# A change to a kernel

A Trainium2 kernel in raw Bass. Each change is traced through the code before it is run; then its result is given, and at the end why.

## The inputs

From the reference program:

~~~python
kernel_name = 'mk_cond_seq_d2_seqx_r2_78c132'
~~~

The reference program's inputs, by name, type and shape:

~~~text
x: float32 [4, 1024, 512]
cond_1024: float32 [4, 512]
L0_cond_ada_w: float32 [512, 3072]
L0_cond_ada_b: float32 [3072]
L0_cond_ssm_w1: float32 [512, 512]
L0_cond_ssm_b1: float32 [512]
L0_cond_ssm_w2: float32 [512, 512]
L0_cond_ssm_b2: float32 [512]
L0_cond_ff_w1: float32 [512, 1024]
L0_cond_ff_b1: float32 [1024]
L0_cond_ff_w2: float32 [1024, 512]
L0_cond_ff_b2: float32 [512]
L1_cond_ln_g: float32 [512]
L1_cond_ln_b: float32 [512]
L1_cond_Wg: float32 [512, 512]
L1_cond_bg: float32 [512]
L1_cond_Wb: float32 [512, 512]
L1_cond_bb: float32 [512]
L1_cond_Wqkv: float32 [1536, 512]
L1_cond_bqkv: float32 [1536]
L1_cond_Wp: float32 [512, 512]
L1_cond_bp: float32 [512]
L1_cond_W1: float32 [2048, 512]
L1_cond_b1: float32 [2048]
L1_cond_W2: float32 [512, 2048]
L1_cond_b2: float32 [512]
~~~

## The kernel

This version passes the check below. Parts that the changes do not touch are left out, as marked.

~~~python
from contextlib import ExitStack
import concourse.bass as bass
from concourse import mybir
P = 128
B, N, D = 4, 1024, 512
T = B * N
FF = 2 * D
H, HD = 16, 32
KT = D // P
FT = FF // P
CH = 512
NCH = T // CH
TT = CH // P
G = B * KT
HG = P // HD
KC = N // P
QH = N // CH
RING = 3
# ... lines 19 to 34 left out
HI, LO = 0, 1
TERMS = ((HI, HI), (HI, LO), (LO, HI))
# ... lines 37 to 40 left out
def split_product(pe, out, stationary, moving, start, stop):
    for n, (a, b) in enumerate(TERMS):
        last = pe.matmul(out, stationary(a), moving(b), start=start and n == 0, stop=stop and n == len(TERMS) - 1)
    return last
# ... lines 45 to 48 left out
def early(nc, *specs):
    with ExitStack() as ctx:
        return [ctx.enter_context(nc.sbuf_tensor(*spec)) for spec in specs]
def load_stack(eng, sh, qs, ks, g, slot):
    for row, part in enumerate((HI, LO, HI)):
        src = sh.qk_d[1, part, g].rearrange("(j d) n -> d j n", d=HD)
        eng.dma_start(ks[HD * row:HD * (row + 1), slot].bitcast(F32), src).then_inc(sh.stack_loaded[slot], 16)
    for half in range(QH):
        for row, part in enumerate((HI, HI, LO)):
            src = sh.qk_d[0, part, g, :, half * CH:(half + 1) * CH].rearrange("(j d) n -> d j n", d=HD)
            eng.dma_start(qs[HD * row:HD * (row + 1), slot, half].bitcast(F32), src).then_inc(sh.stack_loaded[slot], 16)
def load_attended(eng, sh, s):
    for k in range(KT):
        eng.dma_start(sh.projection_a[s % A_RING][:, k].bitcast(F32),
                      sh.at_d[KT * (s // QH) + k, s % QH]).then_inc(sh.a_loaded[s % A_RING], 16)
def load_residual(eng, sh, s):
    eng.dma_start(sh.projection_x[s % A_RING], sh.x2_d[s * CH:(s + 1) * CH].rearrange("(t p) d -> p t d", p=P)).then_inc(sh.x_loaded[s % A_RING], 16)
# ... lines 66 to 78 stand in the diff
        ins.then_inc(sh.p_done, 1)
def split_in_place(eng, sh, n):
    return eng.tensor_tensor(sh.w0[:, LO, n, :], sh.w0_raw[:, LO, n, :], sh.w0[:, HI, n, :].bitcast(F32), ALU.subtract)
def raw_weight(sh, weights, n):
    return sh.w0_raw[:, LO, n, :].rearrange("p (k n) -> p k n", n=weights[n].shape[-1])
def setup_stage(nc, sh, x_in, cond_t, ada_w, wg_t, wb_t, row_bias, lngb, colpack, neg_mask, ident_in, weights):
    with ExitStack() as ctx:
        def sb(name, shape, dt=F32):
            return ctx.enter_context(nc.sbuf_tensor(name, shape, dt))
        def sem(name):
            return ctx.enter_context(nc.semaphore(name))
        SLOTS = 4
# ... lines 91 to 121 left out
        ps = sh.ps
# ... lines 123 to 136 left out
        def _(act):
# ... lines 138 to 140 left out
            act.dma_start(sh.cols[:], colpack).then_inc(consts_loaded, 16)
# ... lines 142 to 144 left out
            act.dma_start(sh.ident[:], ident_in).then_inc(consts_loaded, 16)
# ... lines 146 to 148 left out
            for n in range(2):
                act.wait_ge(raw_loaded[n], 16)
                nc.scalar.copy(sh.w0[:, HI, n, :], sh.w0_raw[:, LO, n, :]).then_inc(w_hi, 1)
        @block.tensor
        def _(pe):
            def turn_rows():
# ... lines 155 to 157 left out
                for i, row in enumerate(TURNED):
                    for k in range(KT):
                        at = (i * KT + k) * B
                        last = pe.transpose(ps[0][:, at:at + B], rows[:, row, k * P:(k + 1) * P], sh.ident[0:B, 0:B])
                last.then_inc(turned_ready, 1)
            pe.wait_ge(cond_loaded, 16)
            for n, row in enumerate(ROW_ORDER):
# ... lines 165 to 170 left out
                for k in range(KT):
                    last = pe.matmul(ps[n][0:B, :], act_t[:, k, :], mod_w[:, n % SLOTS, k, :], start=k == 0, stop=k == KT - 1)
                last.then_inc(row_ps_ready, 1)
        @block.vector
        def _(dve):
# ... lines 176 to 179 left out
            nc.vector.scalar_tensor_tensor(sh.bias_rows[:], br_hi[:].bitcast(F32), mask2[:, 0:1], br_raw[:], ALU.mult, ALU.add)
# ... lines 181 to 187 left out
            for t in range(TT):
                nc.vector.tensor_scalar(sh.xn1[:, t, :], sh.xa[:, t, :], mv[:, t, 0:1], rstd[:, t:t + 1],
                                        ALU.subtract, ALU.mult).then_inc(xn_ready, 1)
            for n, row in enumerate(ROW_ORDER):
# ... lines 192 to 197 left out
                nc.vector.scalar_tensor_tensor(rows[:, row, :], ps[n][0:B, :], one, rows[:, row, :], ALU.add, ALU.add).then_inc(rows_ready, 1)
                if row in (GATE_MSA, GATE_MLP):
                    bias = BIAS_MSA if row == GATE_MSA else BIAS_MLP
                    dve.wait_ge(rows_ready, n + 1)
                    nc.vector.tensor_tensor(rows[:, bias, :], rows[:, bias, :], rows[:, row, :], ALU.mult).then_inc(bias_gated, 1)
                if n == 1:
                    dve.wait_ge(rows_ready, 2)
                    nc.vector.tensor_tensor(rows[:, SLN_S, :], rows[:, GAMMA, :], lngb4[:, 0, :], ALU.mult).then_inc(gb_step, 1)
                    nc.vector.tensor_tensor(rows[:, SLN_T, :], rows[:, GAMMA, :], lngb4[:, 1, :], ALU.mult).then_inc(gb_step, 1)
                    dve.wait_ge(gb_step, 2)
                    nc.vector.tensor_tensor(rows[:, SLN_T, :], rows[:, SLN_T, :], rows[:, BETA, :], ALU.add).then_inc(gb_step, 1)
            dve.wait_ge(turned_ready, 1)
            nc.vector.tensor_copy(sh.mod[:].rearrange("p a k b -> p (a k b)"), ps[0][:, 0:len(TURNED) * KT * B]).then_inc(mod_ready, 1)
        @block.gpsimd
        def _(pool):
# ... lines 213 to 217 left out
            nc.gpsimd.tensor_tensor(ve[:], mv[:, :, 1], sh.eps[:, 0], ALU.add).then_inc(ve_ready, 1)
# ... lines 219 to 221 left out
            for row in SPREAD_ORDER:
                if row in ROW_ORDER:
                    pool.wait_ge(rows_ready, ROW_ORDER.index(row) + 1)
                elif row in (BIAS_MSA, BIAS_MLP):
# ... lines 226 to 231 left out
def l0_stage(nc, sh, x_in, weights, wqkv):
    with ExitStack() as ctx:
        def sb(name, shape, dt=F32):
            return ctx.enter_context(nc.sbuf_tensor(name, shape, dt))
        def sem(name):
            return ctx.enter_context(nc.semaphore(name))
# ... lines 238 to 255 left out
        turned = [sem("l0_t1_done"), sem("l0_t2_done")]
# ... lines 257 to 277 left out
        ps = sh.ps
# ... lines 279 to 295 left out
        def _(sp):
# ... lines 297 to 311 left out
            def store(s, slot):
                if isinstance(s, int) and s == NCH - 1:
                    for t in range(TT):
                        sp.wait_ge(x2_ready, TT * s + t + 1)
                        sp.dma_start(x2_v[s][:, t], x1[:, slot, t]).then_inc(x1_free, 16)
                    return
                sp.wait_ge(x2_ready, TT * (s + 1))
                sp.dma_start(x2_v[s], x1[:, slot]).then_inc(x1_free, 16)
# ... lines 320 to 342 left out
        def _(pe):
            def turn(which, s, half):
                for t in range(TT):
# ... lines 346 to 349 left out
                    for k in range(KT):
                        last = pe.transpose(half[k][:, t * P:(t + 1) * P], xn[which][:, t, k * P:(k + 1) * P], sh.ident[:])
                    last.then_inc(turned[which], 1)
            def to_features(w, src, n_in, ms, half, done):
                for n, m in enumerate(ms):
                    for k in range(n_in):
                        last = split_product(pe, half[n][:], lambda a: w[a][:, k, m * P:(m + 1) * P],
                                             lambda a: src[:, a, k, :], k == 0, k == n_in - 1)
                    last.then_inc(done, 1)
            def to_tokens(w, src, n_in, half, ready_from, done, between=None):
                def add(t, k):
# ... lines 361 to 370 left out
                for t in range(TT):
                    add(t, n_in - 2)
                    add(t, n_in - 1).then_inc(done, 1)
            def second_ff(s, half, at=U_F1, between=None):
                pe.wait_ge(gt_full, uses(s, at) + TT)
# ... lines 376 to 422 left out
        def _(act):
# ... lines 424 to 438 left out
            def step(s, parity, b, b_next, last):
                lo, hi = banks(parity, 0), banks(parity, 1)
                gelu(ACT.Gelu, l1_done, s, U_L1, range(KT), C_B1, lo)
                if isinstance(s, int) and s == 0:
                    for n in range(2, 6):
                        act.wait_ge(ff_loaded[n - 2], 16)
                        nc.scalar.copy(sh.w0[:, HI, n, :], sh.w0_raw[:, LO, n, :]).then_inc(ff_hi, 1)
# ... lines 446 to 456 left out
            for c in range(3):
                act.wait_ge(qkv_loaded[c], 16)
                nc.scalar.copy(sh.w0[:, HI, c, :], sh.w0_raw[:, LO, c, :]).then_inc(qkv_hi, 1)
        @block.vector
        def _(dve):
            def hi_parts(u0, n, dst):
                for i in range(n):
                    dve.wait_ge(gt_full, u0 + i + 1)
                    nc.vector.tensor_copy(dst[:, HI, i, :], gt[:, i % 2, :]).then_inc(gt_hi, 1)
# ... lines 466 to 472 left out
            def ln_apply(which, s, src, dst=None):
                dst = xn[which] if dst is None else dst
                dve.wait_ge(rstd_ready[which], s + which)
                for t in range(TT):
                    if which == 1 and not (isinstance(s, int) and s == 0):
                        dve.wait_ge(turned[which], TT * (s - 1) + t + 1)
                    nc.vector.tensor_scalar(dst[:, t, :], src[:, t, :], mv[:, which, t, 0:1], rstd[:, which, t:t + 1],
                                            ALU.subtract, ALU.mult).then_inc(xn_ready[which], 1)
            def residual(which, s, half, src, dst, done, ready):
                for t in range(TT):
                    dve.wait_ge(done, TT * s + t + 1)
                    dve.wait_ge(biased[which], TT * s + t + 1)
                    nc.vector.tensor_tensor(half[t][:], half[t][:], gate[:, which, :], ALU.mult).then_inc(gated[which], 1)
                    dve.wait_ge(gated[which], TT * s + t + 1)
                    nc.vector.tensor_tensor(dst[:, t, :], half[t][:], src[:, t, :], ALU.add).then_inc(ready, 1)
# ... lines 488 to 530 left out
        def _(pool):
            def lo_parts(u0, n, dst):
                for i in range(n):
                    pool.wait_ge(gt_hi, u0 + i + 1)
                    nc.gpsimd.tensor_tensor(dst[:, LO, i, :], gt[:, i % 2, :], dst[:, HI, i, :].bitcast(F32),
                                            ALU.subtract).then_inc(gt_lo, 1)
            def inv_std(which, s, eps=0):
                s = s - (1 - which)
                pool.wait_ge(mv_ready[which], TT * (s + 1))
                nc.gpsimd.tensor_tensor(ve[:, which, :], mv[:, which, :, 1], sh.eps[:, eps], ALU.add).then_inc(ve_ready[which], 1)
                pool.wait_ge(ve_ready[which], s + 1)
                nc.gpsimd.tensor_tensor(rstd[:, which, :], ve[:, which, :], sh.minus_half[:], ALU.pow).then_inc(rstd_ready[which], 1)
            def add_gated_bias(which, s, b, tokens):
# ... lines 544 to 548 left out
                for t in range(TT):
                    nc.gpsimd.tensor_tensor(tokens[:, t, :], tokens[:, t, :], gated_bias[:, which, :], ALU.add).then_inc(biased[which], 1)
# ... lines 551 to 553 left out
            def step(s, parity, b, b_prev, last):
                first = isinstance(s, int) and s == 0
# ... lines 556 to 578 left out
def qkv_stage(nc, sh):
    with ExitStack() as ctx:
        def sb(name, shape, dt=F32):
            return ctx.enter_context(nc.sbuf_tensor(name, shape, dt))
        def sem(name):
            return ctx.enter_context(nc.semaphore(name))
# ... lines 585 to 601 left out
        turned = sem("qk_turned")
# ... lines 603 to 609 left out
        ps = sh.ps
# ... lines 611 to 613 left out
        def _(sp):
# ... lines 615 to 633 left out
            sp.wait_ge(sh.stack_loaded[RING - 1], 16 * STACK_LOADS)
        @block.tensor
        def _(pe):
            def turn(s, lo=0):
                if lo is not None:
                    pe.wait_ge(qk_lo, lo)
                for t in range(TT):
                    pe.wait_ge(xn_ready, TT * s + t + 1)
                    for k in range(KT):
                        last = pe.transpose(ps[k][:, t * P:(t + 1) * P], xn[:, t, k * P:(k + 1) * P], sh.ident[:])
                    last.then_inc(turned, 1)
            def step(s, parity, last):
                first = isinstance(s, int) and s == 0
                if first:
                    pe.wait_ge(gt_full, KT)
                for k in range(KT if first else 0):
                    pe.wait_ge(gt_hi, k + 1)
                    pe.wait_ge(gt_lo, k + 1)
                    for m in range(KT):
                        ins = split_product(pe, ps[m][:], lambda a: w[:, a, 0, k, m * P:(m + 1) * P],
# ... lines 654 to 658 left out
                for m in range(KT if first else 0, NM):
                    if m >= KT and not (isinstance(s, int) and s == 0):
                        pe.wait_ge(v_ready, TT * (s - 1) + m - KT + 1)
                    for k in range(KT):
                        ins = split_product(pe, ps[m][:], lambda a: w[:, a, m // KT, k, (m % KT) * P:(m % KT + 1) * P],
                                            lambda a: nt[:, parity, a, k, :], k == 0, k == KT - 1)
                    ins.then_inc(qk_done, 1)
                if not last:
                    turn(s + 1, NM * s + KT)
                for t in range(TT):
                    pe.wait_ge(qk_lo, NM * s + KT + t + 1)
                    out = ps[KT + t]
# ... lines 671 to 681 left out
        def _(act):
            def styled(s, b):
                for k in range(KT):
                    waits = [(turned, TT * (s + 1))]
                    if not (isinstance(s, int) and s == 0):
                        waits += [(gt_hi, KT * (s - 1) + k + 1), (gt_lo, KT * (s - 1) + k + 1)]
                    wait_apart(act, sh.act_passed, waits)
                    nc.scalar.activation(gt[:, k, :], ps[k][:], ACT.Identity,
                                         bias=sh.mod[:, 5, k, bass.ds(b, 1)],
                                         scale=sh.mod[:, 4, k, bass.ds(b, 1)]).then_inc(gt_full, 1)
            def step(s, b, b_next, half):
                for m in range(NM):
                    act.wait_ge(qk_done, NM * s + m + 1)
                    act.wait_ge(qk_free, 16 * NM * (s + 1))
                    nc.scalar.activation(qk[:, m, HI, :], ps[m][:], ACT.Identity,
                                         bias=sh.cols[:, C_BQ + m:C_BQ + m + 1]).then_inc(qk_hi, 1)
                if b_next is not None:
                    styled(s + 1, b_next)
                def store(t):
                    act.wait_ge(v_ready, TT * s + t + 1)
                    dst = sh.v_d[bass.ds(KT * b, KT), :, half * TT + t, :]
                    act.dma_start(dst.rearrange("g p f -> p g f"),
                                  v[:, t, :].rearrange("p (g f) -> p g f", g=KT)).then_inc(v_free, 16)
                for t in range(TT):
                    store(t)
# ... lines 707 to 715 left out
        def _(dve):
            def norm(s, slot, loads):
# ... lines 718 to 724 left out
                for t in range(TT):
                    dve.wait_ge(turned, TT * (s - 1) + t + 1)
                    nc.vector.tensor_scalar(xn[:, t, :], x[slot][:, t, :], mv[:, t, 0:1], rstd[:, t:t + 1],
                                            ALU.subtract, ALU.mult).then_inc(xn_ready, 1)
            def hi_parts(s, parity):
                for k in range(KT):
                    dve.wait_ge(gt_full, KT * s + k + 1)
                    nc.vector.tensor_copy(nt[:, parity, HI, k, :], gt[:, k, :]).then_inc(gt_hi, 1)
            def step(s, parity, loads):
                if loads is not None:
                    norm(s + 1, 1 - parity, loads)
                for m in range(NM):
                    dve.wait_ge(qk_hi, NM * s + m + 1)
                    nc.vector.scalar_tensor_tensor(qk[:, m, LO, :], ps[m][:], sh.cols[:, C_BQ + m:C_BQ + m + 1],
                                                   qk[:, m, HI, :].bitcast(F32), ALU.add, ALU.subtract).then_inc(qk_lo, 1)
                if loads is not None:
                    hi_parts(s + 1, 1 - parity)
                if isinstance(s, int) and s == 0:
                    dve.wait_ge(bv_loaded, 16)
                dve.wait_ge(v_free, 16 * TT * (s + 1))
                for t in range(TT):
                    dve.wait_ge(v_done, TT * s + t + 1)
                    nc.vector.tensor_tensor(v[:, t, :], ps[KT + t][:], bv[:], ALU.add).then_inc(v_ready, 1)
# ... lines 748 to 755 left out
            nc.vector.memset(sh.early_ks[96:98, RING - 1].bitcast(F32), 1.0)
# ... lines 757 to 761 left out
        def _(pool):
            def inv_std(s):
                pool.wait_ge(mv_ready, TT * s)
                nc.gpsimd.tensor_tensor(ve[:], mv[:, :, 1], sh.eps[:, 1], ALU.add).then_inc(ve_ready, 1)
                pool.wait_ge(ve_ready, s)
                nc.gpsimd.tensor_tensor(rstd[:], ve[:], sh.minus_half[:], ALU.pow).then_inc(rstd_ready, 1)
            def lo_parts(s, parity):
                for k in range(KT):
                    pool.wait_ge(gt_hi, KT * s + k + 1)
                    nc.gpsimd.tensor_tensor(nt[:, parity, LO, k, :], gt[:, k, :],
                                            nt[:, parity, HI, k, :].bitcast(F32), ALU.subtract).then_inc(gt_lo, 1)
# ... lines 773 to 777 left out
                lo_parts(2 * b, 0)
                inv_std(2 * b + 1)
                lo_parts(2 * b + 1, 1)
def attention_stage(nc, sh, wp_t):
    with ExitStack() as ctx:
        def sb(name, shape, dt=F32):
            return ctx.enter_context(nc.sbuf_tensor(name, shape, dt))
        def sem(name):
            return ctx.enter_context(nc.semaphore(name))
# ... lines 787 to 798 stand in the diff
        sh.projection_a = [a01[:, 0], a01[:, 1], a23[:, 0], a23[:, 1]]
        sh.projection_x = [x01[:, 0], x01[:, 1], x23[:, 0], x23[:, 1]]
        sb("at_stacks_place", [P, 2 * RING * HG * N])
        qs, ks = sh.early_qs, sh.early_ks
        v = sb("at_v", [P, RING, KC, P])
        probs = sb("at_probs", [P, 4, HG, CH])
        psum2 = sb("at_pair", [P, 2, HG, CH])
        av_sb = sb("at_av_sb", [P, QH, CH])
        den_sb = sb("at_den_sb", [P, QH, CH])
        rden = sb("at_rden", [P, QH, CH])
        den_c = sb("at_den_c", [P, QH, DW])
        rden_c = sb("at_rden_c", [P, QH, DW])
        prod = sb("at_prod", [P, QH, CH])
        out = sb("at_out", [P, QH, 2, CH], F32R)
        mrow = sb("at_mrow", [P, QH, UNITS])
        neg_t = sb("at_neg_t", [UNITS, 2, P])
        ones_col = sb("at_ones_col", [P, HD])
        wp_raw = psum2[:, 0]
        stack_loaded = sh.stack_loaded
        negm_loaded = sem("at_negm_loaded")
        ones_ready, ones_col_ready = sem("at_ones_ready"), sem("at_ones_col_ready")
        et_done, exp_done = sem("at_et_done"), sem("at_exp_done")
        e_done, max_done = sem("at_e_done"), sem("at_max_done")
        mrow_clear = sem("at_mrow_clear")
# ... lines 823 to 829 stand in the diff
        rden_loaded = [sem(f"at_rden_loaded{i}") for i in range(QH)]
        last_hi = sem("at_last_hi")
# ... lines 832 to 840 stand in the diff
            return QH * g + h + 1
        def groups(eng, group):
            group(0, 2, nth=0, first=True)
            with eng.Fori(0, 4) as k:
                for i in range(RING):
                    group(3 * k + i + 1, i, nth=k + (i + 2) // RING)
            group(13, 0, nth=4)
            group(14, 1, nth=5, load=False)
            group(15, 2, load=False, with_next=False)
        def units_of_step(g, slot, i, with_next):
            if i >= SWITCH and not with_next:
                return []
            whose, at = (g + 1, (slot + 1) % RING) if i >= SWITCH else (g, slot)
            n = 2 * ((i - SWITCH) % STEPS)
            return [(whose, at, (n + a) // UNITS, (n + a) % UNITS, QH * UNITS * whose + n + a) for a in range(2)]
        FIRST_UNITS = 2 * LEAD
        block = ctx.enter_context(nc.Block())
        @block.sync
        def _(sp):
            def load_group(g, slot):
                load_stack(sp, sh, qs, ks, g, slot)
                load_v(g, slot)
            def load_v(g, slot):
                sp.dma_start(v[:, slot], sh.v_d[g]).then_inc(stack_loaded[slot], 16)
            def place_neg(g, slot, half):
                sp.wait_ge(negt_taken, halves(g, half))
                for part in range(2):
# ... lines 868 to 874 stand in the diff
                sp.sem_inc(sh.sp_passed, 1)
                sp.dma_start(den_c[:, half],
                             den_sb[0:P:HD, half].rearrange("j (r c) -> j r c", c=DW)).then_inc(den_spread[half], 16)
            def widen_rden(g, half):
                first = isinstance(g, int) and g == 0
                sp.wait_ge(rden_ready, halves(g, half))
                if not first:
                    sp.sem_inc(sh.sp_passed, 1)
                    sp.wait_ge(rden_loaded[half], 16 * HG * g)
# ... lines 884 to 886 left out
                if not first:
                    sp.sem_inc(sh.sp_passed, 1)
                    sp.wait_ge(out_hi, halves(g, half) - 2)
                sp.sem_inc(sh.sp_passed, 1)
                for j in range(HG):
                    sp.dma_start(rden[HD * j:HD * (j + 1), half],
                                 sh.rden_d[half, j].partition_broadcast(HD)).then_inc(rden_loaded[half], 16)
            def store(g, half):
                sp.wait_ge(out_ready, halves(g, half))
                sp.dma_start(sh.at_d[g, half], out[:, half].bitcast(F32)).then_inc(out_free[half], 16)
            def group(g, slot, nth=None, first=False, load=True, with_next=True):
                if not with_next:
                    sp.wait_ge(av_done, STEPS * g)
                    for half in range(QH):
                        sp.wait_ge(out_free[half], 16 * (KT + 1))
                    for half in range(QH):
                        load_attended(sp, sh, half)
                        load_residual(sp, sh, half)
                    for b in range(2):
                        load_style(sp, sh, b)
                if not first and load:
# ... lines 908 to 923 stand in the diff
            load_group(2, 1)
            groups(sp, group)
            for half in range(QH):
                store(G - 1, half)
            for half in range(QH):
                sp.wait_ge(sh.a_loaded[half], 16 * KT)
                sp.wait_ge(sh.x_loaded[half], 16)
                sp.wait_ge(sh.st_loaded[half], 32)
        @block.tensor
        def _(pe):
            def max_unit(unit, keys):
                g, slot, half, u, n = unit
                j, c = u // TT, u % TT
                if keys == 0 and not (isinstance(n, int) and n < 2):
# ... lines 938 to 952 stand in the diff
                pe.wait_ge(exp_done, HG * (STEPS * g + i + 1))
                if kc == 0 and not (isinstance(g, int) and g == 0 and i == 0):
                    pe.wait_ge(av_taken, QH * g + i // KC)
                for j in range(HG):
                    rows = slice(HD * j, HD * (j + 1))
# ... lines 958 to 989 stand in the diff
                    if with_next and i == SWITCH:
# ... lines 991 to 1016 stand in the diff
                    turn_max(0, 0)
                for keys in range(2):
                    max_unit((0, RING - 1, n // UNITS, n % UNITS, n), keys)
            pe.wait_ge(ones_ready, 1)
# ... lines 1021 to 1036 stand in the diff
                act.wait_ge(av_done, STEPS * g + KC * (half + 1))
# ... lines 1038 to 1048 stand in the diff
                        act.wait_ge(av_done, STEPS * g + i - 3)
# ... lines 1050 to 1070 stand in the diff
                dve.wait_ge(e_done, 2 * (n + 1))
                nc.vector.tensor_reduce(mrow[:, half, u:u + 1], e_ps[u % 2], AX.XY, ALU.max).then_inc(max_done, 1)
            def negate_max(g, half):
# ... lines 1074 to 1082 stand in the diff
                    dve.wait_ge(rden_stored[half], 16 * g)
                nc.vector.reciprocal(rden_c[:, half], den_c[:, half]).then_inc(rden_ready, 1)
            def group(g, slot, nth=None, first=False, load=True, with_next=True):
                for i in range(STEPS):
                    units = units_of_step(g, slot, i, with_next)
                    for unit in units[0:1]:
                        take_max(*unit)
                    if i == TURN[1]:
                        negate_max(g, 1)
                    if with_next and i == TURN[0]:
# ... lines 1093 to 1101 stand in the diff
            nc.vector.memset(neg_t[:], 0.0).then_inc(mrow_clear, 1)
            dve.wait_ge(mrow_clear, 2)
            dve.sem_inc(out_free[0], 16)
            dve.sem_inc(out_free[1], 16)
            for n in range(FIRST_UNITS):
                take_max(0, RING - 1, n // UNITS, n % UNITS, n)
# ... lines 1108 to 1114 stand in the diff
            dve.wait_ge(av_taken, halves(G - 1, 1))
            dve.wait_ge(out_ready, halves(G - 1, 1) - 2)
            dve.wait_ge(out_free[1], 16 * G)
            nc.vector.tensor_tensor(out[:, 1, HI], av_sb[:, 1], rden[:, 1], ALU.mult).then_inc(last_hi, 1)
            nc.vector.tensor_tensor(prod[:, 1], av_sb[:, 1], rden[:, 1], ALU.mult).then_inc(last_hi, 1)
            dve.wait_ge(last_hi, 2)
            dve.wait_ge(out_ready, halves(G - 1, 0))
            nc.vector.tensor_tensor(out[:, 1, LO], prod[:, 1], out[:, 1, HI].bitcast(F32), ALU.subtract).then_inc(out_ready, 1)
        @block.gpsimd
        def _(pool):
            def multiply(g, half):
                pool.wait_ge(av_taken, halves(g, half))
                pool.wait_ge(rden_loaded[half], 16 * HG * (g + 1))
                nc.gpsimd.tensor_tensor(prod[:, half], av_sb[:, half], rden[:, half], ALU.mult).then_inc(prod_ready, 1)
            def round_off(g, half):
                pool.wait_ge(out_free[half], 16 * (g + 1))
                nc.gpsimd.tensor_tensor(out[:, half, HI], av_sb[:, half], rden[:, half], ALU.mult).then_inc(out_hi, 1)
            def remain(g, half):
                pool.wait_ge(prod_ready, halves(g, half))
                pool.wait_ge(out_hi, halves(g, half))
# ... lines 1135 to 1140 stand in the diff
                        if pair == 1:
                            remain(g - 1, 0)
                        if pair == 3:
                            multiply(g - 1, 1)
                        if pair == 4:
                            round_off(g - 1, 1)
                        if pair == 5:
# ... lines 1148 to 1158 stand in the diff
            nc.gpsimd.tensor_tensor(sh.wp[:, LO], wp_raw[:], sh.wp[:, HI].bitcast(F32), ALU.subtract).then_inc(wp_lo, 1)
            pool.wait_ge(wp_lo, 1)
            groups(pool, group)
            multiply(G - 1, 0)
            round_off(G - 1, 0)
            remain(G - 1, 0)
PROJECTION_TILES = (("o_x01", [P, 2, TT, D], F32), ("o_a23", [P, 2, KT, 2, CH], F32R), ("o_a01", [P, 2, KT, 2, CH], F32R),
                    ("o_x23", [P, 2, TT, D], F32), ("o_style", [P, 2, 2, D], F32))
PROJECTION_WORDS = 2 * 2 * TT * D + 2 * 2 * KT * 2 * CH + 2 * 2 * D
def out_stage(nc, sh, y_out):
    with ExitStack() as ctx:
        def sb(name, shape, dt=F32):
            return ctx.enter_context(nc.sbuf_tensor(name, shape, dt))
        def sem(name):
            return ctx.enter_context(nc.semaphore(name))
# ... lines 1174 to 1191 left out
        def _(sp):
            def load_chunk(s):
                if s >= A_RING:
                    sp.wait_ge(p_done, TT * (s - A_RING + 1))
                if s == LAST - 1:
                    for half in range(QH):
                        sp.wait_ge(sh.out_free[half], 16 * (G + 1))
# ... lines 1199 to 1202 left out
            def store(s):
                sp.wait_ge(y_ready, TT * (s + 1))
                sp.dma_start(y_v[s], z[:, s % 2]).then_inc(z_free[s % 2], 16)
            for s in range(2, A_RING):
                load_chunk(s)
            for s in range(LAST):
                if s + A_RING < NCH:
                    load_chunk(s + A_RING)
                if s >= 1:
                    store(s - 1)
                if s % 2 == 0 and 2 <= s < NCH - 2:
                    load_style(sp, sh, s // 2 + 1)
            store(LAST - 1)
# ... lines 1216 to 1221 left out
        def _(pe):
            for s in range(1, NCH):
                project_chunk(pe, sh, s)
        @block.vector
        def _(dve):
            def add_residual(s, t):
                dve.wait_ge(p_done, TT * s + t + 1)
                nc.vector.tensor_tensor(h1[:, s % 2, t, :], sh.ps[4 * (s % 2) + t][:], sh.projection_x[s % A_RING][:, t, :], ALU.add).then_inc(h1_ready, 1)
# ... lines 1230 to 1234 left out
            def centre(s, t):
                dve.wait_ge(mv_ready, TT * s + t + 1)
                nc.vector.scalar_tensor_tensor(z[:, s % 2, t, :], h1[:, s % 2, t, :], mv[:, s % 2, t, 0:1],
                                               sh.style[:, s // 2 % 2, 0], ALU.subtract, ALU.mult).then_inc(centred, 1)
            def finish(s, t):
                dve.wait_ge(centred, TT * s + t + 1)
                dve.wait_ge(h1t_ready, TT * s + t + 1)
                nc.vector.scalar_tensor_tensor(z[:, s % 2, t, :], z[:, s % 2, t, :], rstd[:, s % 2, t:t + 1], h1t[:, t, :],
                                               ALU.mult, ALU.add).then_inc(y_ready, 1)
# ... lines 1244 to 1267 left out
        def _(pool):
            def inv_std(s):
                pool.wait_ge(mv_ready, TT * (s + 1))
                nc.gpsimd.tensor_tensor(ve[:], mv[:, s % 2, :, 1], sh.eps[:, 1], ALU.add).then_inc(ve_ready, 1)
                pool.wait_ge(ve_ready, s + 1)
                nc.gpsimd.tensor_tensor(rstd[:, s % 2], ve[:], sh.minus_half[:], ALU.pow).then_inc(rstd_ready, 1)
            def add_shift(s, t, after):
# ... lines 1275 to 1277 left out
                nc.gpsimd.tensor_tensor(h1t[:, t, :], h1[:, s % 2, t, :], sh.style[:, s // 2 % 2, 1], ALU.add).then_inc(h1t_ready, 1)
# ... lines 1279 to 1287 left out
def build(nc, x, cond_t, ada_w, wg_t, wb_t, row_bias, lngb, colpack, biasrows, neg_mask, ident, w1, w2, fw1, fw2, wqkv, wp_t, y,
          stages=5):
    with ExitStack() as ctx:
        sh = Shared()
        def sb(name, shape, dt=F32):
            return ctx.enter_context(nc.sbuf_tensor(name, shape, dt))
        sh.psum = ctx.enter_context(nc.psum_tensor("banks", [P, 8, CH], F32))
        sh.ps = [sh.psum[:, i] for i in range(8)]
        sh.ident = sb("ident_sb", [P, P])
        sh.cols = sb("cols", [P, NCOL])
        sh.mod = sb("mod", [P, len(TURNED), KT, B])
        sh.ones2 = sb("ones2", [2, P], F32R)
        sh.bias_rows = sb("bias_rows", [2, D], F32R)
        sh.minus_half = sb("minus_half", [P, TT])
        sh.eps = sb("eps", [P, 2, TT])
        sh.act_passed, sh.dve_passed, sh.pe_passed, sh.sp_passed = (ctx.enter_context(nc.semaphore(f"{e}_passed")) for e in ("act", "dve", "pe", "sp"))
        sh.biasrows_in = biasrows
        sh.rows_d = nc.dram_tensor("rows_scratch", [len(SPREAD), B, D], F32, kind="Internal").ap()
        sh.x2_d = nc.dram_tensor("x2_scratch", [T, D], F32, kind="Internal").ap()
        sh.qk_d = nc.dram_tensor("qk_scratch", [2, 2, G, P, N], F32, kind="Internal").ap()
        sh.v_d = nc.dram_tensor("v_scratch", [G, P, KC, P], F32, kind="Internal").ap()
        sh.rden_d = nc.dram_tensor("rden_scratch", [QH, HG, CH], F32, kind="Internal").ap()
        sh.at_d = nc.dram_tensor("attn_scratch", [G, QH, P, 2, CH], F32, kind="Internal").ap()
# ... lines 1311 to 1313 left out
        sh.stack_loaded = [ctx.enter_context(nc.semaphore(f"stack_loaded{i}")) for i in range(RING)]
        sh.a_loaded, sh.x_loaded, sh.st_loaded = ([ctx.enter_context(nc.semaphore(f"o_{n}_loaded{i}")) for i in range(size)]
                                                  for n, size in (("a", A_RING), ("x", A_RING), ("st", 2)))
        sh.out_free = [ctx.enter_context(nc.semaphore(f"at_out_free{i}")) for i in range(QH)]
        sh.p_done, sh.h1_ready = (ctx.enter_context(nc.semaphore("o_" + n)) for n in ("p_done", "h1_ready"))
        sh.early_qs, sh.early_ks = early(nc, ("early_qs", [P, RING, QH, HG, CH], F32R), ("early_ks", [P, RING, HG, N], F32R))
# ... lines 1320 to 1334 left out
        sh.wp = ctx.enter_context(nc.sbuf_tensor("wp", [P, 2, KT, D], F32R, side="right"))
# ... lines 1336 to 1339 left out
def layout(i):
# ... lines 1341 to 1343 left out
    cols = lambda v: v.reshape(-1, P).T
# ... lines 1345 to 1376 left out
~~~

## The check

Each version is built for the chip and then run in the instruction-level simulator with its race detector on. The run must end, and the outputs must be finite and agree with the reference within bounds. A version can fail by a data race, a semaphore race, a deadlock, NaN or inf, wrong values, a read of memory that it has not written, or a refusal by the build. The simulator fills memory that was never written with NaN and refuses most reads of bytes that still belong to an earlier tile. The race detector takes semaphore waits and drains, with what follows from them, as order. Queue order serves between TensorE's matmuls and transposes, except in the row-tile case below; on another engine it does not order a compute instruction's write after an earlier compute instruction's read, whatever the distance. It also counts as data races, when nothing orders them, two engines on one PSUM bank and 32-partition quadrant, reads included; two matmuls from different row tiles of one tiling mode into one bank and quadrant; and two Pool instructions in which different Q7 cores both read or both write the same 16 partitions, the cores being counted from each operand's start partition. A wait on an engine's compute instruction covers its earlier compute instructions. Most reads of SBUF or PSUM bytes last written under another tensor's name are refused, padding included.

## Change 1, to the kernel above

~~~diff
--- before.py
+++ after.py
@@ -66,13 +66,15 @@
 def load_style(eng, sh, b):
     for i in range(2):
         eng.dma_start(sh.style[:, b % 2, i], sh.rows_d[2 + i, b].partition_broadcast(P)).then_inc(sh.st_loaded[b % 2], 16)
-def project_chunk(pe, sh, s):
+def project_chunk(pe, sh, s, bank_free=None):
     a = sh.projection_a[s % A_RING]
     pe.wait_ge(sh.a_loaded[s % A_RING], 16 * KT * (s // A_RING + 1))
     for t in range(TT):
         acc = sh.ps[4 * (s % 2) + t]
         if s >= 2:
             pe.wait_ge(sh.h1_ready, TT * (s - 2) + t + 1)
+        if bank_free is not None and t == 2:
+            pe.wait_ge(*bank_free)
         add_bias(pe, sh, acc[:])
         for k in range(KT):
             ins = split_product(pe, acc[:], lambda part: a[:, k, part, t * P:(t + 1) * P], lambda part: sh.wp[:, part, k, :], False, k == KT - 1)
@@ -787,12 +789,12 @@
         STEPS = QH * KC
         PAIRS = STEPS // 2
         UNITS = HG * TT
-        LEAD = 13
+        LEAD = 12
         SWITCH = STEPS - LEAD
-        TURN = (SWITCH + KC + 1, SWITCH + 1)
+        TURN = (SWITCH + KC, SWITCH)
         PARTS = 2
         DC = CH // PARTS
-        DEN_STEP = KC // 2 - 1
+        LAG = 2
         ROWS = P // HG
         DW = CH // ROWS
         x01, a23, a01, x23, sh.style = early(nc, *PROJECTION_TILES)
@@ -823,7 +825,7 @@
         mrow_turned, negt_hi, negt_taken = sem("at_mrow_turned"), sem("at_negt_hi"), sem("at_negt_taken")
         av_done, av_taken = sem("at_av_done"), sem("at_av_taken")
         pair_ready = sem("at_pair_ready")
-        den_done, den_taken = sem("at_den_done"), sem("at_den_taken")
+        den_done, den_added = sem("at_den_done"), sem("at_den_added")
         den_spread = [sem(f"at_den_spread{i}") for i in range(QH)]
         rden_ready = sem("at_rden_ready")
         rden_stored = [sem(f"at_rden_stored{i}") for i in range(QH)]
@@ -832,9 +834,10 @@
         prod_ready, out_hi, out_ready = sem("at_prod_ready"), sem("at_out_hi"), sem("at_out_ready")
         wp_loaded, wp_split, wp_lo = sem("at_wp_loaded"), sem("at_wp_split"), sem("at_wp_lo")
         out_free = sh.out_free
-        et = sh.ps[0:2]
-        e_ps = [sh.psum[:, 2:4], sh.psum[:, 4:6]]
-        av_ps, den_ps = sh.ps[6], sh.ps[7]
+        et = sh.ps[0:3]
+        e_ps = [sh.psum[:, 3:5], sh.psum[:, 5:7]]
+        av_ps = sh.ps[7]
+        EVEN_SLOTS, ODD_SLOTS, SHARED_SLOT = (0, 1, 2, 1), (2, 0, 1, 2), 0
         SOFTMAX_SCALE = float(D) ** -0.5
         LOADS = 16 * (STACK_LOADS + 1)
         def halves(g, h):
@@ -868,7 +871,7 @@
                     dst = qs[96 + part:97 + part, slot, half].bitcast(F32).rearrange("o j (c q) -> o (j c) q", q=P)
                     sp.dma_start(dst, neg_t[:, part]).then_inc(negm_loaded, 16)
             def spread_den(g, half):
-                sp.wait_ge(den_taken, halves(g, half))
+                sp.wait_ge(den_added, PAIRS // 2 * halves(g, half))
                 if not (isinstance(g, int) and g == 0):
                     sp.sem_inc(sh.sp_passed, 1)
                     sp.wait_ge(rden_ready, halves(g, half) - 2)
@@ -908,16 +911,17 @@
                     sp.wait_ge(av_done, STEPS * g)
                     load_group(g + 2, (slot + 2) % RING)
                 if not first:
-                    store(g - 1, 0)
                     spread_den(g - 1, 1)
                 place_neg(g, slot, 1)
                 if not first:
                     widen_rden(g - 1, 1)
-                    store(g - 1, 1)
+                    store(g - 1, 0)
                 spread_den(g, 0)
                 if with_next:
                     place_neg(g + 1, (slot + 1) % RING, 0)
                 widen_rden(g, 0)
+                if not first:
+                    store(g - 1, 1)
             load_v(0, RING - 1)
             load_group(1, 0)
             place_neg(0, RING - 1, 0)
@@ -938,15 +942,19 @@
                     pe.wait_ge(max_done, n - 1)
                 pe.matmul(e_ps[u % 2][:, keys, :], qs[0:96, slot, half, j, c * P:(c + 1) * P],
                           ks[0:96, slot, j, keys * CH:(keys + 1) * CH], start=True, stop=True).then_inc(e_done, 1)
+            def shared_slot_free(g, i):
+                pe.wait_ge(exp_done, HG * (STEPS * g + i) + 1)
             def turn_max(g, half):
                 pe.wait_ge(max_done, UNITS * halves(g, half))
-                if not (isinstance(g, int) and g == 0):
-                    pe.wait_ge(den_taken, halves(g, half) - 2)
-                pe.transpose(den_ps[0:UNITS, 0:P], mrow[:, half], sh.ident[:]).then_inc(mrow_turned, 1)
+                pe.transpose(et[SHARED_SLOT][0:UNITS, 0:P], mrow[:, half], sh.ident[:]).then_inc(mrow_turned, 1)
             def energies(g, slot, i, j):
-                if not (isinstance(g, int) and HG * (STEPS * g + i) + j < 2):
-                    pe.wait_ge(exp_done, HG * (STEPS * g + i) + j - 1)
-                pe.matmul(et[j % 2][:], ks[0:98, slot, j, (i % KC) * P:(i % KC + 1) * P],
+                e = HG * (STEPS * g + i) + j
+                taken = e - 1 if (i % 2, j) in ((0, 3), (1, 0)) else e - 2
+                if not (isinstance(g, int) and e < 3):
+                    pe.wait_ge(exp_done, taken)
+                if (i % 2, j) == (1, 1) and not (isinstance(g, int) and g == 0 and i // 2 < LAG):
+                    pe.wait_ge(den_added, PAIRS * g + i // 2 - LAG + 1)
+                pe.matmul(et[(EVEN_SLOTS, ODD_SLOTS)[i % 2][j]][:], ks[0:98, slot, j, (i % KC) * P:(i % KC + 1) * P],
                           qs[0:98, slot, i // KC, j, :], start=True, stop=True).then_inc(et_done, 1)
             def av(g, slot, i):
                 kc = i % KC
@@ -958,32 +966,38 @@
                     last = pe.matmul(av_ps[rows, :], v[:, slot, kc, rows], probs[:, kc % 4, j, :],
                                      start=kc == 0, stop=kc == KC - 1)
                 last.then_inc(av_done, 1)
-            def den(g, pair, parts, turned=None):
+            def den(g, pair, bank, sums, turned=None):
                 pe.wait_ge(pair_ready, PAIRS * g + pair + 1)
-                n = pair % (KC // 2)
-                if n == 0 and not (isinstance(g, int) and g == 0 and pair == 0):
-                    pe.wait_ge(den_taken, QH * g + pair // (KC // 2))
                 if turned is not None:
                     pe.wait_ge(negt_taken, turned)
-                for part in parts:
+                for part in reversed(range(PARTS)):
                     cols = slice(DC * part, DC * (part + 1))
-                    for j in range(HG):
-                        last = pe.matmul(den_ps[HD * j:HD * (j + 1), cols], ones_col[:], psum2[:, pair % 2, j, cols],
-                                         start=n == 0 and part == 0, stop=n == KC // 2 - 1 and part == PARTS - 1)
-                    if part == PARTS - 1:
-                        last.then_inc(den_done, 1)
-            def den_of_step(g, i, with_next):
-                if i == KC // 2:
+                    for n, tile in enumerate(sums):
+                        for j in range(HG):
+                            last = pe.matmul(bank[HD * j:HD * (j + 1), cols], ones_col[:], tile[:, j, cols],
+                                             start=part == PARTS - 1 and n == 0, stop=part == 0 and n == len(sums) - 1)
+                last.then_inc(den_done, 1)
+            def burst(g, slot, i, first, with_next):
+                if i == 0 and first:
                     return
-                if i == KC // 2 + 1:
-                    den(g, 0, range(PARTS), halves(g, 1))
-                elif i == KC + KC // 2 + 1:
-                    den(g, PAIRS // 2, range(PARTS), halves(g + 1, 0) if with_next else None)
-                elif i > KC // 2 and i != KC + KC // 2:
-                    den(g, (i - KC // 2) // 2, [i % 2])
+                whose, at, step = (g, slot, i) if i else (g - 1, (slot + 2) % RING, STEPS)
+                av(whose, at, step - 2)
+                shared_slot_free(g, i)
+                turned = None
+                if i == TURN[1]:
+                    turn_max(g, 1)
+                    turned = halves(g, 1)
+                if i == TURN[0] and with_next:
+                    turn_max(g + 1, 0)
+                    turned = halves(g + 1, 0)
+                av(whose, at, step - 1)
+                pair = i // 2 - LAG
+                if pair >= 0:
+                    den(g, pair, et[SHARED_SLOT], [psum2[:, pair % 2]], turned)
+                elif not first:
+                    den(g - 1, PAIRS + pair, et[SHARED_SLOT], [psum2[:, pair % 2]])
             def group(g, slot, nth=None, first=False, load=True, with_next=True):
                 nxt = (slot + 1) % RING
-                prev = (slot + 2) % RING
                 for i in range(STEPS):
                     if i % KC == 0:
                         pe.wait_ge(negm_loaded, 32 * halves(g, i // KC))
@@ -991,26 +1005,11 @@
                         pe.wait_ge(stack_loaded[nxt], LOADS * (nth + 1))
                     products = [(unit, keys) for unit in units_of_step(g, slot, i, with_next) for keys in range(2)]
                     for j in range(HG):
-                        if j < 2:
-                            for product in products[j:j + 1]:
-                                max_unit(*product)
+                        for product in products[j:j + 1]:
+                            max_unit(*product)
+                        if j == HG - 1 and i % 2 == 0:
+                            burst(g, slot, i, first, with_next)
                         energies(g, slot, i, j)
-                        if j >= 2:
-                            for product in products[j:j + 1]:
-                                max_unit(*product)
-                        if j == 1:
-                            if i >= 1:
-                                av(g, slot, i - 1)
-                            elif not first:
-                                av(g - 1, prev, STEPS - 1)
-                            if i == TURN[1]:
-                                turn_max(g, 1)
-                            if with_next and i == TURN[0]:
-                                turn_max(g + 1, 0)
-                            if i >= KC // 2:
-                                den_of_step(g, i, with_next)
-                            elif not first:
-                                den(g - 1, PAIRS - 2 + i // 2, [i % 2])
             pe.wait_ge(stack_loaded[RING - 1], 16 * STACK_LOADS)
             for n in range(FIRST_UNITS):
                 if n == UNITS + 2:
@@ -1021,16 +1020,13 @@
             pe.wait_ge(ones_col_ready, 1)
             pe.wait_ge(stack_loaded[RING - 1], LOADS)
             groups(pe, group)
-            av(G - 1, RING - 1, STEPS - 1)
-            den(G - 1, PAIRS - 2, range(PARTS))
-            for n in (2, 3):
-                for j in range(HG):
-                    last = pe.matmul(den_ps[HD * j:HD * (j + 1), :], ones_col[:], probs[:, n, j, :], start=False, stop=n == 3)
-            last.then_inc(den_done, 1)
+            for i in (STEPS - 2, STEPS - 1):
+                av(G - 1, RING - 1, i)
+            den(G - 1, PAIRS - 2, et[2], [psum2[:, 0], probs[:, 2], probs[:, 3]])
             pe.wait_ge(wp_lo, 1)
             pe.wait_ge(exp_done, HG * STEPS * G)
             pe.wait_ge(max_done, QH * UNITS * G)
-            project_chunk(pe, sh, 0)
+            project_chunk(pe, sh, 0, bank_free=(den_added, PAIRS * G - 1))
         @block.scalar
         def _(act):
             def take_av(g, half):
@@ -1038,11 +1034,6 @@
                 if not (isinstance(g, int) and g == 0):
                     act.wait_ge(out_hi, halves(g, half) - 2)
                 nc.scalar.activation(av_sb[:, half], av_ps[:], ACT.Copy, scale=SOFTMAX_SCALE).then_inc(av_taken, 1)
-            def take_den(g, half):
-                act.wait_ge(den_done, KC // 2 * halves(g, half))
-                if not (isinstance(g, int) and g == 0):
-                    act.wait_ge(den_spread[half], 16 * g)
-                nc.scalar.copy(den_sb[:, half], den_ps[:]).then_inc(den_taken, 1)
             def group(g, slot, nth=None, first=False, load=True, with_next=True):
                 for i in range(STEPS):
                     if not (first and i < 4):
@@ -1050,21 +1041,16 @@
                         act.wait_ge(pair_ready, PAIRS * g + (i - 4) // 2 + 1)
                     for j in range(HG):
                         act.wait_ge(et_done, HG * (STEPS * g + i) + j + 1)
-                        nc.scalar.activation(probs[:, i % 4, j, :], et[j % 2][:], ACT.Exp).then_inc(exp_done, 1)
-                        if j == 1 and i == KC:
+                        nc.scalar.activation(probs[:, i % 4, j, :], et[(EVEN_SLOTS, ODD_SLOTS)[i % 2][j]][:], ACT.Exp).then_inc(exp_done, 1)
+                        if j == 2 and i == KC:
                             take_av(g, 0)
-                        if j == 1 and i == 0 and not first:
+                        if j == 2 and i == 0 and not first:
                             take_av(g - 1, 1)
-                    if i == KC // 2 - 1 and not first:
-                        take_den(g - 1, 1)
-                    if i == KC + KC // 2 - 1:
-                        take_den(g, 0)
             act.dma_start(wp_raw[:], wp_t.rearrange("(k p) n -> p k n", p=P)).then_inc(wp_loaded, 16)
             act.wait_ge(wp_loaded, 16)
             nc.scalar.copy(sh.wp[:, HI], wp_raw[:]).then_inc(wp_split, 1)
             groups(act, group)
             take_av(G - 1, 1)
-            take_den(G - 1, 1)
         @block.vector
         def _(dve):
             def take_max(g, slot, half, u, n):
@@ -1074,9 +1060,19 @@
                 dve.wait_ge(mrow_turned, halves(g, half))
                 if not (isinstance(g, int) and g == 0 and half == 0):
                     dve.wait_ge(negm_loaded, 32 * (halves(g, half) - 1))
-                nc.vector.tensor_scalar(neg_t[:, HI].bitcast(F32R), den_ps[0:UNITS, 0:P], -1.0, None, ALU.mult).then_inc(negt_hi, 1)
+                nc.vector.tensor_scalar(neg_t[:, HI].bitcast(F32R), et[SHARED_SLOT][0:UNITS, 0:P], -1.0, None, ALU.mult).then_inc(negt_hi, 1)
                 dve.wait_ge(negt_hi, halves(g, half))
-                nc.vector.scalar_tensor_tensor(neg_t[:, LO], den_ps[0:UNITS, 0:P], -1.0, neg_t[:, HI], ALU.mult, ALU.subtract).then_inc(negt_taken, 1)
+                nc.vector.scalar_tensor_tensor(neg_t[:, LO], et[SHARED_SLOT][0:UNITS, 0:P], -1.0, neg_t[:, HI], ALU.mult, ALU.subtract).then_inc(negt_taken, 1)
+            def add_den(g, pair, bank=et[SHARED_SLOT]):
+                half, n = divmod(pair, PAIRS // 2)
+                dve.wait_ge(den_done, PAIRS * g + pair + 1)
+                if n == 0:
+                    if not (isinstance(g, int) and g == 0):
+                        dve.wait_ge(den_spread[half], 16 * g)
+                    nc.vector.tensor_copy(den_sb[:, half], bank[:]).then_inc(den_added, 1)
+                else:
+                    dve.wait_ge(den_added, PAIRS * g + pair)
+                    nc.vector.tensor_tensor(den_sb[:, half], bank[:], den_sb[:, half], ALU.add).then_inc(den_added, 1)
             def invert(g, half):
                 dve.wait_ge(den_spread[half], 16 * (g + 1))
                 if not (isinstance(g, int) and g == 0):
@@ -1093,9 +1089,14 @@
                         negate_max(g + 1, 0)
                     for unit in units[1:2]:
                         take_max(*unit)
-                    if i == DEN_STEP + 2 and not first:
+                    pair = i // 2 - LAG
+                    if i % 2 == 0 and pair >= 0:
+                        add_den(g, pair)
+                    elif i % 2 == 0 and not first:
+                        add_den(g - 1, PAIRS + pair)
+                    if i == 5 and not first:
                         invert(g - 1, 1)
-                    if i == KC + DEN_STEP + 2:
+                    if i == KC + 5:
                         invert(g, 0)
             nc.vector.memset(ones_col[:], 1.0).then_inc(ones_col_ready, 1)
             nc.vector.memset(mrow[:], 0.0).then_inc(mrow_clear, 1)
@@ -1108,7 +1109,8 @@
                 if n == UNITS + 1:
                     negate_max(0, 0)
             groups(dve, group)
-            dve.wait_ge(den_taken, halves(G - 1, 1))
+            add_den(G - 1, PAIRS - 2, et[2])
+            dve.wait_ge(den_added, PAIRS * G - 1)
             dve.wait_ge(out_hi, halves(G - 1, 1) - 2)
             nc.vector.reciprocal(rden[:, 1], den_sb[:, 1]).then_inc(rden_ready, 1)
             dve.wait_ge(rden_ready, halves(G - 1, 1))
@@ -1135,6 +1137,11 @@
                 nc.gpsimd.tensor_tensor(out[:, half, LO], prod[:, half], out[:, half, HI].bitcast(F32), ALU.subtract).then_inc(out_ready, 1)
             def group(g, slot, nth=None, first=False, load=True, with_next=True):
                 for pair in range(PAIRS if with_next else PAIRS - 1):
+                    pool.wait_ge(exp_done, HG * (STEPS * g + 2 * pair + 2))
+                    if not (first and pair < 2):
+                        pool.wait_ge(den_done, PAIRS * g + pair - 1)
+                    a = 2 * pair % 4
+                    nc.gpsimd.tensor_tensor(psum2[:, pair % 2], probs[:, a], probs[:, a + 1], ALU.add).then_inc(pair_ready, 1)
                     if not first:
                         if pair == 0:
                             round_off(g - 1, 0)
@@ -1148,11 +1155,6 @@
                             remain(g - 1, 1)
                     if pair == PAIRS - 1:
                         multiply(g, 0)
-                    pool.wait_ge(exp_done, HG * (STEPS * g + 2 * pair + 2))
-                    if not (first and pair < 2):
-                        pool.wait_ge(den_done, PAIRS * g + pair - 1)
-                    a = 2 * pair % 4
-                    nc.gpsimd.tensor_tensor(psum2[:, pair % 2], probs[:, a], probs[:, a + 1], ALU.add).then_inc(pair_ready, 1)
             nc.gpsimd.memset(ks[96:98, 0:RING - 1].bitcast(F32), 1.0).then_inc(ones_ready, 1)
             pool.wait_ge(ones_ready, 1)
             pool.wait_ge(wp_split, 1)
~~~

### Trace

1. Hunks in order.
- `project_chunk`: optional wait before t == 2.
- Constants: `LEAD` 13→12, so `SWITCH` = 16-12 = 4 and `TURN` = (12, 4). `DEN_STEP` goes and `LAG` = 2 arrives.
- Semaphores: `den_taken` becomes `den_added`.
- Banks: `et` is 0-2, `e_ps` is 3-4 and 5-6, `av_ps` is 7, and denominators share bank 0.
- SP: `spread_den` waits on `den_added`, and the stores move.
- PE: new slot order, `energies` waits, `den`, `burst` and tail.
- ACT: `take_den` goes, and `take_av` moves to j == 2.
- DVE: `negate_max` reads bank 0, `add_den` is new, and the inverts sit at 5 and 13.
- Pool: the pair add comes first in each pair.

2. Slot reuse in `energies`. Per two steps the slots are 0,1,2,1 then 2,0,1,2. Is every earlier reader covered?
- Even j0 reuses slot 0 of e-3, even j1 slot 1 of e-3, and even j2 slot 2 of e-3. Each needs exp_done ≥ e-2, which is `taken`.
- Even j3 reuses e-2 and needs e-1. Odd j0 reuses e-2 and needs e-1. Both are the listed exceptions.
- Odd j1 reuses e-5. Odd j2 and j3 reuse e-3.
- With e < 3, slots 0,1,2 are fresh, except that bank 0 held `turn_max(0, 0)`. The `negm_loaded` ≥ 32 wait at i = 0 follows `place_neg`, which waits `negt_taken` 1.
ACT indexes the same tuples, so it reads the bank that PE filled.

3. Bank 0 sharing. At even i, before j = 3, `shared_slot_free` waits exp_done ≥ 4(16g+i)+1, so the exp of (i,0) has read the bank. Then come the turn, the den and DVE's read. The next PE write of bank 0 is odd j1, with `den_added` ≥ 8g + i//2 - 1.
- g ≥ 1, i = 1: the value is 8g-1. Burst i = 0 made den(g-1, 6), whose add is number 8g-1. It matches.
- i = 3: 8g, which is den(g-1, 7).
- i = 5: 8g+1, den(g, 0). i = 15: 8g+6, den(g, 5).
- Group 0, i = 1 and 3: no den and no wait.
ACT reads bank 0 only after that matmul, so no two engines share the bank unordered.

4. Turns in bank 0. Units at i = 4..15 are 0..23 of g+1, and i = 0..3 gives 24..31 of g. The start-up makes 24. Half 0 is complete after i = 11 and is turned at 12; half 1 is complete after i = 3 and is turned at 4. `turn_max` waits 16·halves, which is exactly that. Could den overwrite the transpose before DVE reads it? `den` waits `negt_taken` `turned` first, and both turn steps have pair ≥ 0 (0 and 4). DVE needs only `take_max` of the step's first unit before negating; PE has issued all four products before the burst. No cycle. At start-up PE turns at n = 18 and DVE negates after n = 17; PE's unit 18 needs max_done 17, already given.

5. Accumulation in `den`. Part 1 goes first with start, clearing the bits of the whole bank in quadrant j. Part 0 has no start, finds clear bits and overwrites, which the Trainium skill's PSUM page describes. The four j cover four quadrants. In the tail with three tiles, the later tiles add where bits are set. The values are right, and the matmuls are all from one row tile.

6. `add_den` counts. Pair 0 or 4 copies after `den_spread[half]` ≥ 16g: g earlier spreads of that half have landed. Other pairs add after `den_added` ≥ 8g+pair, its own predecessor. Half 0 sums pairs 0-3 and half 1 sums 4-7. `spread_den` waits 4·halves: (g,0) gives 8g+4 and (g,1) gives 8g+8. Each add has one PSUM and one SBUF input, legal on VectorE. `bank=et[SHARED_SLOT]` is evaluated after both names exist.

7. probs and psum2 reuse. ACT step i waits av_done 16g+i-3. i = 4 and 5 need av 0 and 1, made by burst 2; i = 0 of g needs av(g-1,12), from burst 14. pair_ready for i = 2 is 8g, pair 7 of g-1. Pool pair p waits den_done 8g+p-1, meaning den p-2, from burst i = 2p. That burst needs pair p-2 and exps up to (2p,0), and that exp needs pair p-2 too. The chain goes only backwards in time. Group g pair 0 needs 8g-1, den(g-1,6) at burst 0.

8. `take_av` at j == 2. At i = 8 ACT waits av_done 16g+8, from burst 8, which asks of step 8 only exp(8,0). Burst 10's av kc = 0 waits av_taken 2g+1. At i = 0 of g, av(g-1,15) is in burst 0, likewise before j = 3; its `av_taken` wait is met in burst 2. No deadlock.

9. SP order: spread(g-1,1), place_neg(g,1), widen(g-1,1), store(g-1,0), spread(g,0), place_neg(g+1,0), widen(g,0), store(g-1,1). Can it close a cycle?
- Spread(g-1,1) needs the add at DVE step 2, and invert at 5 needs that spread.
- Widen(g-1,1) follows and Pool's multiply at pair 3 takes it.
- Store(g-1,0) needs remain at pair 1.
- Spread(g,0) needs the add at step 10, and invert at 13 follows.
- Store(g-1,1) needs remain at pair 5. Pool's round_off(g,1) needs it one group later, at pair 4. Round_off(g,0), in group g+1 pair 0, needs store(g-1,0), already issued.
Every wait points to earlier work.

10. Did the moved stores lose an ordering? `prod[:, 0]` is read by remain(g-1,0) and rewritten by multiply(g,0), both on Pool, where queue order does not order a write after a read. multiply waits `rden_loaded` of widen(g,0), issued after SP met `out_ready` in store(g-1,0). Ordered. For half 1, multiply(g,1) waits for widen(g,1) in SP group g+1, after store(g-1,1) in group g. Ordered. av_sb is guarded by `out_hi`.

11. Stack loads. `load_group(g+2)` waits av_done 16g; av(g-1,15) is now in burst 0, after all energies of g-1 on PE. In group 15 the same wait, 240, frees slots 0 and 1. x01 lies on qs slot 0 (words 0-4096), a01 on ks slots 0-1 (12288-20480), and style on v slots 0-1. Group 15 uses slot 2.

12. Tail. Bursts of group 15 end at den pair 5. Then av 14 and 15 wait all their exps, so bank 2 is free; den(15, 6) sums psum2[0] and probs 2, 3 (steps 14, 15) and makes den_done 127. DVE's add gives den_added 127 = `PAIRS * G - 1`. `project_chunk` writes bank 0 (pair 5's add was awaited at odd j1, exps awaited), bank 1 (exps), bank 2 after `bank_free`, and bank 3 after max_done 512. DVE does not depend on the projection, so the wait ends.

13. Semaphores and left-out parts. `den_done` is raised by PE alone and `den_added` by DVE alone. The DMA counters `den_spread` and `out_free` have each previous transfer awaited through `rden_ready` and `out_ready` before the next is issued. Lines 884-886 and `add_bias` are left out and untouched. No tile grows. The entry into the next stage, with banks 4-7, rests on the block end as printed.

14. Weighing. No fault was found. The riskiest new access is the den and turn traffic in bank 0; `pe.wait_ge(den_added, PAIRS * g + i // 2 - LAG + 1)` together with `shared_slot_free` closes it, with `negt_taken` for the transpose. The forecast is that the version passes, with some doubt left for the tight cross-engine chains.

Verdict before the run: it passes the check (chance of passing: 86 in 100).

### Result

The version passed the check. It also gave the right result on a Trainium2 chip.

## Why change 1 passed

A near version failed with a data race:

~~~text
PsumBankConflict: PSUM bank conflict (core 0): Activation READ(banks) and the earlier PE WRITE(banks) both use PSUM bank 0, partitions 0-31, and nothing orders them: the earlier instruction is PE instruction #3957 and engine Activation is only synchronized with PE instructions through #3955.
Prior Instruction I-6126 :  PE Matmult wait:S[at_exp_done]>=3 out=[dt.float32@banks_set:[[4096, 128], [1, 512]]] in=[dt.float32r@early_qs_set+8704:[[12288, 98], [1, 512]], dt.float32r@early_ks_set+9344:[[12288, 98], [1, 128]]] start_tensor_calc=True stop_tensor_calc=True tile_size=(128, 128) tile_position=(0, 0)  update:S[at_et_done]++1
[cut]
~~~

From that version to this one:

~~~diff
--- before.py
+++ after.py
@@ -67,5 +67,5 @@
     for i in range(2):
         eng.dma_start(sh.style[:, b % 2, i], sh.rows_d[2 + i, b].partition_broadcast(P)).then_inc(sh.st_loaded[b % 2], 16)
-def project_chunk(pe, sh, s):
+def project_chunk(pe, sh, s, bank_free=None):
     a = sh.projection_a[s % A_RING]
     pe.wait_ge(sh.a_loaded[s % A_RING], 16 * KT * (s // A_RING + 1))
@@ -74,4 +74,6 @@
         if s >= 2:
             pe.wait_ge(sh.h1_ready, TT * (s - 2) + t + 1)
+        if bank_free is not None and t == 2:
+            pe.wait_ge(*bank_free)
         add_bias(pe, sh, acc[:])
         for k in range(KT):
@@ -1025,5 +1027,5 @@
             pe.wait_ge(exp_done, HG * STEPS * G)
             pe.wait_ge(max_done, QH * UNITS * G)
-            project_chunk(pe, sh, 0)
+            project_chunk(pe, sh, 0, bank_free=(den_added, PAIRS * G - 1))
         @block.scalar
         def _(act):
@@ -1040,5 +1042,5 @@
                     for j in range(HG):
                         act.wait_ge(et_done, HG * (STEPS * g + i) + j + 1)
-                        nc.scalar.activation(probs[:, i % 4, j, :], et[j % 2][:], ACT.Exp).then_inc(exp_done, 1)
+                        nc.scalar.activation(probs[:, i % 4, j, :], et[(EVEN_SLOTS, ODD_SLOTS)[i % 2][j]][:], ACT.Exp).then_inc(exp_done, 1)
                         if j == 2 and i == KC:
                             take_av(g, 0)
~~~

PE writes each energy into a slot chosen by `EVEN_SLOTS`/`ODD_SLOTS`, so ACT must read by the same tuples. The line that keeps this right is `et[(EVEN_SLOTS, ODD_SLOTS)[i % 2][j]][:], ACT.Exp`.

The near version kept `et[j % 2][:]`. Its message names a PE Matmult with `wait:S[at_exp_done]>=3` writing bank 0. That is e = 5, i.e. (i, j) = (1, 1): `taken` = 5 - 2 = 3 and `ODD_SLOTS[1]` = 0.

ACT is synchronized through #3955 while the write is #3957. This fits ACT at (1, 0): it waits `et_done` ≥ 5, which covers only the e = 4 matmul. That matmul wrote bank 2, but ACT read bank 0. One `max_unit` product lies between the two energies, hence the gap of two. The ACT instruction is not printed, so its index is likely rather than named.

With the tuples, ACT reads only the bank whose matmul it awaited. PE's `exp_done` waits guard rewriting. The deciding rule, no unordered pair of engines on one bank and quadrant, is in the message and the PSUM skill page.

The near diff also adds `bank_free`, which orders `project_chunk`'s bank 2 write after the last `add_den` read. No run shows its absence alone.

The trace in hindsight. Step 2 decided it: it recounted the slot distances (e-2, e-3 and e-5 all covered by `taken`) and noted that ACT indexes the same tuples, the very line the near version lacked. Step 3's `den_added` values (8g-1 at i = 1, 8g+6 at i = 15) and step 12's 127 recount correctly, and step 12 also named `bank_free`. The pass settles the deadlock doubt over the cross-engine chains in steps 7 to 9. Step 13 rested partly on left-out lines: 884-886, `add_bias`, and the entry into the next stage. The chip run gave the right result too.

To carry over. When a change replaces a simple rotation of PSUM banks with a table, check that every reader on another engine indexes the same table as the writer, and that the semaphore count it awaits belongs to the matmul that wrote that bank.
